# A change to a kernel

A Trainium2 kernel in raw Bass. Each change is traced through the code before it is run; then its result is given, and at the end why.

## The inputs

From the reference program:

~~~python
kernel_name = 'mk_metaformer_d1_conv_nhwc256_r4_9af472'
~~~

The reference program's inputs, by name, type and shape:

~~~text
x: float32 [2, 32, 32, 64]
L0_conv_W_prep: float32 [64, 1280]
L0_conv_b_prep: float32 [1280]
L0_conv_intrinsic: float32 [8, 15, 15, 65]
L0_conv_W_fin: float32 [256, 64]
L0_conv_b_fin: float32 [64]
L0_ffn_Wr: float32 [64, 8]
L0_ffn_br: float32 [8]
L0_ffn_ln_g: float32 [8, 64]
L0_ffn_ln_b: float32 [8, 64]
L0_ffn_W1: float32 [8, 64, 256]
L0_ffn_b1: float32 [8, 256]
L0_ffn_W2: float32 [8, 256, 64]
L0_ffn_b2: float32 [8, 64]
~~~

## The kernel

This version passes the check below. Parts that the changes do not touch are left out, as marked.

~~~python
from contextlib import ExitStack
import concourse.bass as bass
from concourse import mybir
F32 = mybir.dt.float32
F32R = mybir.dt.float32r
I32 = mybir.dt.int32
BF16 = mybir.dt.bfloat16
ALU = mybir.AluOpType
ACT = mybir.ActivationFunctionType
AX = mybir.AxisListType
P = 128
C = 64
NH, HD = 8, 32
WH = 8
WT = WH * WH
NW = 32
NPAIR = NW // 2
NG = NPAIR // 4
TOK = NW * WT
SIDE = 2 * WH - 1
NREL = SIDE * SIDE
NE, HID = 8, 256
EPS_C, EPS_T, EPS_S = 1e-6, 1e-5, 1e-5
QN, Q, K_, KM, V = range(5)
LAG = 16
# ... lines 26 to 43 stand in the diff
        plan += [(u, b, r) for u, b, r in pe_steps(step)]
    return plan
# ... lines 46 to 53 stand in the diff
                s += [(("v", t + 2), 6, 1), (("v", t + 3), 7, 1)]
    if 1 <= t <= NPAIR:
        s.append((("o", t - 1), 2 + (t - 1) % 2, 1))
    if 2 <= t <= NPAIR + 1 and (t - 2) % 4 == 3:
        s.append((("ss", (t - 2) // 4), 4, 1))
    def late(lag, *uses):
        j, r = divmod(t - lag, 4)
# ... lines 61 to 68 stand in the diff
    product = [(("e", u - 1), 5 - (u - 1) % 2, 1)] if 1 <= u <= 4 * NG else []
    gates = [(("gb", u - 1), 7, 1)] if 1 <= u <= 4 * NG else []
    s += product + gates if u < 4 * NG else gates + product
    return s + late(11, (("y",), 6)) + late(6, (("st",), 6)) + late(14, (("x2",), 6)) + late(LAG + 5, (("out",), 6))
def metaformer_kernel(nc, x, W_prep, b_prep, rel, rel0, W_fin, b_fin, Wr, br, ln_g, ln_b, W1, b1,
                      W2, b2, out):
    before, at_fill, at_drain = {}, {}, {}
    fills, drains = [0] * 8, [0] * 8
    open_part = {}
    for use, bank, readers in make_plan():
        if readers == 0:
            if bank not in open_part:
                open_part[bank] = drains[bank]
            before[use] = (bank, open_part[bank])
            continue
        before[use] = (bank, open_part.pop(bank, drains[bank]))
# ... lines 85 to 87 left out
    with ExitStack() as ctx:
        sem = lambda name: ctx.enter_context(nc.semaphore(name))
        bank_filled = [sem(f"bank{b}_filled") for b in range(8)]
        bank_drained = [sem(f"bank{b}_drained") for b in range(8)]
        PS = [ctx.enter_context(nc.psum_tensor(f"PS{b}", [P, 512], F32)) for b in range(8)]
        def filled(*use):
            return bank_filled[at_fill[use][0]], at_fill[use][1]
        def drained(*use):
            return bank_drained[at_drain[use][0]], at_drain[use][1]
# ... lines 97 to 108 left out
        XR = sb("XR", [P, NPAIR, C])
        W2s = sb("W2s", [P, 16, C])
        XF = sb("XF", [P, NW, WT])
# ... lines 112 to 124 left out
        LNG = sb("LNG", [P, NE])
        LNB = sb("LNB", [P, NE])
# ... lines 127 to 129 left out
        MV = sb("MV", [P, NPAIR, 2])
        RZ = sb("RZ", [P, 3, NG, 4])
        NHALF = sb("NHALF", [P, 32])
        BNS = sb("BNS", [P, 4, 6])
# ... lines 134 to 141 left out
        late = [cursor[0]]
        TMG = sb("TMG", [P, 16, 512])
        WS = sb("WS", [C, 1024], at=sq_at)
        WT_ = sb("WT_", [P, 4, 2, 2, C], at=sq_at)
        REL = sb("REL", [P, 2, 2, NREL], at=sq_at)
        RB = sb("RB", [P, NREL], at=sq_at)
        TAM = sb("TAM", [P, SLOT, SIDE, SIDE], at=sq_at)
        BPS = sb("BPS", [P, SLOT], at=sq_at)
        VE = sb("VE", [P, NPAIR], at=sq_at)
        RS = sb("RS", [P, NPAIR], at=sq_at)
        RA = sb("RA", [P, NPAIR], at=sq_at)
        BNX = sb("BNX", [P, NPAIR, 6], at=sq_at)
        WARM = sb("WARM", [P, 1], at=sq_at)
        NB = sb("NB", [P, NPAIR], at=sq_at)
# ... lines 156 to 164 left out
        PX = sb("PX", [P, 4, NE], at=late)
        M1 = sb("M1", [P, 4], at=late)
        AR = sb("AR", [P, 4, NE], at=late)
        PG = [sb(f"PG{n}", [P, 4, NE], at=late) for n in range(2)]
# ... lines 169 to 171 left out
        PR = sb("PR", [P, 4, NE], at=late)
# ... lines 173 to 177 left out
        BV = [sb(f"BV{n}", [P, 2, 4, 2, HD + 1]) for n in range(4)]
        early, w_at = [cursor[0]], [cursor[0]]
        XN = sb("XN", [P, NPAIR, 2, C], at=early)
        TAN = sb("TAN", [P, SLOT, SIDE, SIDE], at=early)
        AT = sb("AT", [P, SLOT, C], at=early)
# ... lines 183 to 197 left out
        lnb_in = sem("lnb_in")
        b1_in = sem("b1_in")
        reln_in = sem("reln_in")
        relm_in = sem("relm_in")
        rel0_in = sem("rel0_in")
        small_in = sem("small_in")
        moved_out = sem("moved_out")
        hop_added = sem("hop_added")
        moved_in = sem("moved_in")
        w1r_in = sem("w1r_in")
        result_out = sem("result_out")
        dve_step = sem("dve_step")
# ... lines 210 to 215 stand in the diff
        rsc_ready = sem("rsc_ready")
        rz_ready = sem("rz_ready")
        bp_in = sem("bp_in")
# ... lines 219 to 225 stand in the diff
        wrr_ready = sem("wrr_ready")
        z2_ready = sem("z2_ready")
        x2hi_ready = sem("x2hi_ready")
        arg_ready = sem("arg_ready")
        tanh_ready = sem("tanh_ready")
        gates_ready = sem("gates_ready")
        gates_wide = sem("gates_wide")
# ... lines 233 to 238 left out
        def twice(x):
            return x.unsqueeze(1).to_broadcast([P, 2, C])
        block = ctx.enter_context(nc.Block())
        @block.sync
        def _(sp):
            for j in range(2):
                sp.dma_start(XR[:, 4 * j:4 * j + 4, :], x[:, 4 * j:4 * j + 4, :]).then_inc(x_in[j], 16)
            sp.dma_start(WS[:, :], W_prep[:, 0:V * 256]).then_inc(wprep_in, 16)
            sp.dma_start(REL[:, 1, :, :], rel[:, 1, :, :]).then_inc(relm_in, 16)
            sp.dma_start(REL[:, 0, :, :], rel[:, 0, :, :]).then_inc(reln_in, 16)
# ... lines 249 to 259 left out
            for tile in range(16):
                sp.wait_ge(*drained("m", tile))
                sp.dma_start(moved[P * tile:P * tile + P, :], TMG[:, tile, :]).then_inc(moved_out, 16)
            sp.wait_ge(moved_out, 16 * 16)
            rows = moved.rearrange("(i w) f -> i w f", w=NW)
            for k in range(NPAIR // 2):
# ... lines 266 to 268 left out
            sp.wait_ge(*filled("score", NPAIR // 2 - 1))
            for half in range(2):
                if half:
                    sp.wait_ge(w1l_ready, 4)
                for d in range(2):
                    sp.dma_start(W1R[d * C:d * C + C, :, :], W1[:, 4 * half:4 * half + 4, :]).then_inc(w1r_in, 16)
            for j in range(NG):
# ... lines 276 to 282 stand in the diff
            def step(ins):
                n[0] += 1
                ins.then_inc(pool_step, 1)
                pool.wait_ge(pool_step, n[0])
# ... lines 287 to 297 stand in the diff
            step(pool.memset(CEN[0:C, 0:C], -1.0 / WT))
            step(pool.memset(CEN[C:P, C:P], -1.0 / WT))
# ... lines 300 to 320 stand in the diff
            step(pool.memset(ONES2[:, :], 0.0))
            step(pool.memset(ONES2[0:C, 0:1], 1.0))
            step(pool.memset(ONES2[C:P, 1:2], 1.0))
            step(pool.memset(TRI[:, :, :], 1.0))
            pool.affine_select(out=TRI[:, :, :], in_=TRI[:, :, :], compare_op=ALU.is_gt, fill=0.0, base=0,
                               pattern=[[1, NE], [-1, NE]], channel_multiplier=0).then_inc(consts_ready, 1)
            for m, v in enumerate(BV):
                step(pool.memset(v[:, :, :, :, :], 0.0))
                step(pool.memset(v[0:C, :, :, 0, HD:HD + 1], 1.0))
                pool.memset(v[C:P, :, :, 1, HD:HD + 1], 1.0).then_inc(bv_zeroed, 1)
# ... lines 331 to 337 stand in the diff
                                ALU.add).then_inc(hop_added, 1)
            def widen(j, ep):
                if j >= 1:
                    pool.wait_ge(*filled("gb", 4 * j - 4 + ep))
                G.tensor_copy(PW[:, ep, :, :, :], PG[j % 2][:, :, 2 * ep:2 * ep + 2].unsqueeze(3)
                              .to_broadcast([P, 4, 2, C])).then_inc(gates_wide, 1)
            for t in range(NPAIR + 13):
                j, r = divmod(t - 6, 4)
                if r == 0 and 0 <= j < NG:
                    pool.wait_ge(*drained("st", j))
                    vb = VB[:, :, :, :].rearrange("p q h g -> p (q h g)")
                    step(G.tensor_scalar(vb, vb, 0.0, 1.0 / (WT - 1), ALU.max, ALU.mult))
                    step(G.tensor_scalar(vb, vb, EPS_S, None, ALU.add))
                    if j >= 1:
                        pool.wait_ge(on_ready, 4 * j)
                    G.tensor_tensor(RSC[:, :, :, :].rearrange("p q h g -> p (q h g)"), vb, NHALF[:, :],
                                    ALU.pow).then_inc(rsc_ready, 1)
                j, r = divmod(t - 16, 4)
                if r == 0 and 0 <= j < NG:
                    if j == 0:
                        pool.wait_ge(*drained("score", NPAIR - 1))
                    pool.wait_ge(gates_ready, j + 1)
                    widen(j, 0)
                j, r = divmod(t - 12, 4)
                if r == 0 and 0 <= j < NG:
# ... lines 363 to 365 left out
                    work = RZ[:, 2, j, :]
                    step(G.tensor_scalar(work, v, EPS_T, None, ALU.add))
                    G.tensor_tensor(r1, work, NHALF[:, 0:4], ALU.pow).then_inc(rz_ready, 1)
# ... lines 369 to 372 left out
                    G.tensor_tensor(r2, work, NHALF[:, 0:4], ALU.pow).then_inc(rz_ready, 1)
                    pool.wait_ge(rz_ready, 3 * j + 2)
                    G.tensor_tensor(work, work, r2, ALU.mult).then_inc(rz_ready, 1)
# ... lines 376 to 381 left out
        def _(pe):
            def begin(*use):
                bank, count = before[use]
                if count:
                    pe.wait_ge(bank_drained[bank], count)
                return PS[bank]
            def end(ins, *use):
                ins.then_inc(bank_filled[at_fill[use][0]], 1)
            def shift_bias():
                begin("b1", 0)
                begin("b1", 1)
                for e in range(4):
                    for c in range(2):
                        for r in range(2):
                            rows = slice(C * r, C * r + C)
                            m = nc.tensor.matmul(PS[4 + r][:, 2 * e + c:2 * e + c + 1],
                                                 W1E[rows, e * HID + c * P:e * HID + c * P + P],
                                                 LNB[rows, 4 * r + e:4 * r + e + 1], start=True, stop=True)
                            if (e, c) == (3, 1):
                                end(m, "b1", r)
            def weights():
# ... lines 403 to 415 stand in the diff
                for g in range(2):
                    for h in range(4):
                        rows = slice(HD * h, HD * h + HD)
                        ps = begin(kind, h) if g == 0 else PS[before[(kind, h)][0]]
                        m = nc.tensor.matmul(ps[:, g * NREL:g * NREL + NREL],
                                             WT_[rows, KM if n else QN, g, :, :].rearrange("p d c -> p (d c)"),
                                             REL[rows, n, g, :], start=True, stop=(n == 1))
                        if n == 1 and g == 1:
                            end(m, kind, h)
                    for h in range(4 if n == 0 else 0):
                        rows = slice(HD * h, HD * h + 2)
                        ps = PS[before[(kind, h)][0]]
                        m = nc.tensor.matmul(ps[:, g * NREL:g * NREL + NREL], SEL[rows, g, :], RB[rows, :],
                                             start=False, stop=True)
                        if g == 1:
                            end(m, kind, h)
            def products():
                for g in range(2):
                    for h in range(4):
                        rows = slice(HD * h, HD * h + HD)
                        ps = begin("a", h) if g == 0 else PS[4 + h]
                        m = nc.tensor.matmul(ps[:, g * C:g * C + C], WT_[rows, Q, g, :, :].rearrange("p d c -> p (d c)"),
# ... lines 438 to 440 left out
            def pattern(kind, m):
                mem = TAM if kind == "m" else TAN
                for r in range(2):
                    begin(kind, 2 * m + r)
                for u in range(4):
                    for r in range(2):
                        token = 4 * (2 * m + r) + u
                        ty, tx = divmod(token, WH)
                        rows = slice(C * r, C * r + C)
                        window = mem[rows, :, WH - 1 - ty:2 * WH - 1 - ty, WH - 1 - tx:2 * WH - 1 - tx]
                        last = nc.tensor.matmul(PS[before[(kind, 2 * m + r)][0]][32 * u:32 * u + 32, :],
                                                XF[rows, :, token], window, start=True, stop=True)
                        if u == 3:
                            end(last, kind, 2 * m + r)
            def mixed_keys(m):
                for r in range(2):
                    begin("yk", 2 * m + r)
                for a in range(2):
                    for r in range(2):
                        part, slot = divmod(2 * m + r, SLOT)
# ... lines 461 to 463 left out
                        last = nc.tensor.matmul(PS[bank][C * a:C * a + C, :], AT[rows, slot, :],
# ... lines 465 to 467 left out
            def turned(tile):
                pe.wait_ge(*drained("n", tile))
# ... lines 470 to 480 left out
            def values(t):
                for a in range(2):
                    begin("v", t + a)
                for b in range(2):
                    for g in range(2):
                        for a in range(2):
                            rows = slice(C * a, C * a + C)
                            lo = (2 * (t + a) + b) * WT
                            m = nc.tensor.matmul(PS[6 + a][C * g:C * g + C, b * P:b * P + P], XC[rows, lo:lo + WT],
# ... lines 490 to 492 left out
            def scores(t):
                for n in range(SLOT * (t // 8), SLOT * (t // 8) + SLOT):
                    pe.wait_ge(*drained("yk", n))
                for a in range(2):
                    begin("score", t + a)
                for b in range(2):
                    for g in range(2):
                        for a in range(2):
                            rows = slice(C * a, C * a + C)
                            dst = PS[a][C * g:C * g + C, :].rearrange("p (h b o) -> p h b o", h=4, b=2)[:, :, b, :]
                            m = nc.tensor.matmul(dst, XF[rows, 2 * (t + a) + b, :],
                                                 Y[rows, 4 * g:4 * g + 4, t // 2, C * b:C * b + C],
                                                 start=True, stop=True)
# ... lines 506 to 547 stand in the diff
                centred(j)
# ... lines 549 to 554 stand in the diff
            values(0)
            scores(0)
            for tile in range(16):
                turned(tile)
            def weighted(t):
                pe.wait_ge(*drained("score", t))
                pe.wait_ge(*drained("v", t))
# ... lines 562 to 585 left out
            def down(u):
                ep = u % 4
                ps = begin("e", u)
                for c in range(2):
                    pe.wait_ge(*drained("h", 4 * u + 2 * c))
                    pe.wait_ge(*drained("h", 4 * u + 2 * c + 1))
# ... lines 592 to 596 left out
            for t in range(LAG + 4 * NG + 2):
                for use, _, _ in pe_steps(t):
# ... lines 599 to 613 left out
                    elif kind == "st":
                        pe.wait_ge(*drained("ss", a))
# ... lines 616 to 629 left out
                    elif kind == "y":
                        if a == 0:
                            pe.wait_ge(small_in, 16 * N_SMALL)
                        pe.wait_ge(*drained("on", a, 1))
# ... lines 634 to 639 left out
                    elif kind == "lg":
                        if a == 0:
                            pe.wait_ge(wrr_ready, 1)
                        pe.wait_ge(*drained("x2", a))
                        ps = begin("lg", a)
                        for q in range(4):
                            lo = (4 * a + q) * P
# ... lines 647 to 656 left out
                    elif kind == "gb":
                        pe.wait_ge(gates_wide, a + 1)
# ... lines 659 to 663 left out
                    elif kind == "h":
# ... lines 665 to 667 left out
                        if a % 16 == 0:
                            pe.wait_ge(*drained("x2", a // 16))
# ... lines 670 to 672 left out
                    elif kind == "out":
                        last = a == NG - 1
                        pe.wait_ge(gate_done, 3 * a + (2 if last else 3))
                        ps = begin("out", a)
                        for src in [AC[a % 2], GM] if last else [AC[a % 2]]:
                            if src is GM:
                                pe.wait_ge(*drained("e", 4 * NG - 1))
# ... lines 680 to 687 left out
        def copy_table(engine, copy, kind, h):
            engine.wait_ge(*filled(kind, h))
            bank = before[(kind, h)][0]
            src = PS[bank][:, 0:2 * NREL].rearrange("p (g r) -> p g r", g=2)
            if kind == "tn":
                src = src[:, :, ::-1]
            if kind == "tn":
                dst = TAN[:, 2 * h:2 * h + 2, :, :].rearrange("p g y x -> p g (y x)")
            else:
                dst = TAM[:, :, :, :].rearrange("p (g h) y x -> p g h (y x)", g=2)[:, :, h, :]
            copy(dst, src).then_inc(bank_drained[bank], 1)
        def copy_moved(engine, copy, tile):
            b = before[("m", tile)][0]
            engine.wait_ge(*filled("m", tile))
            copy(TMG[:, tile, :], PS[b][:, :]).then_inc(bank_drained[b], 1)
        def store_turn(engine, copy, tile):
            b = before[("n", tile)][0]
            engine.wait_ge(*filled("n", tile))
            copy(TNT[:, tile, :], PS[b][:, :]).then_inc(bank_drained[b], 1)
        def store_keys(engine, copy, n):
            part, slot = divmod(n, SLOT)
            bank = before[("yk", n)][0]
            engine.wait_ge(*filled("yk", n))
            copy(Y[:, slot, 4 * part:4 * part + 4, :].rearrange("p k o -> p (k o)"), PS[bank][:, :])\
                .then_inc(bank_drained[bank], 1)
        @block.scalar
        def _(act):
            A = nc.scalar.activation
# ... lines 716 to 748 stand in the diff
                          PS[4 + h][:, 0:P].rearrange("p (g c) -> p g c", g=2),
# ... lines 750 to 763 stand in the diff
                else:
                    act.wait_ge(*filled("o", tv - 4))
                b = 6 + tv % 2
                act.wait_ge(*filled("v", tv))
                for g in range(2):
                    last = A(BV[tv % 4][g * C:g * C + C, :, :, g, 0:HD].rearrange("p b h d -> p (b h) d"),
                             PS[b][g * C:g * C + C, 0:256].rearrange("p (n d) -> p n d", d=HD), ACT.Copy)
                last.then_inc(bank_drained[b], 1)
# ... lines 772 to 781 stand in the diff
                ep = u % 4
                c, d = divmod(r, 2)
                col = 2 * (2 * ep + d) + c
                act.wait_ge(*filled("h", n))
                if n >= 8:
                    act.wait_ge(*filled("e", u - 2))
                b = n % 4
                A(HR[n % 8][:, :], PS[b][:, :], ACT.Gelu, bias=B1P[:, col:col + 1]).then_inc(bank_drained[b], 1)
            def high_half(t):
                j, r = divmod(t - 14, 4)
                if r == 0 and 0 <= j < NG:
                    act.wait_ge(*filled("x2", j))
                    b = before[("x2", j)][0]
                    A(X2[:, 512 * j:512 * j + 512], PS[b][:, :], ACT.Copy).then_inc(x2hi_ready, 1)
            def output_transposed(t):
                j, r = divmod(t - 10, 4)
                if r == 0 and 0 <= j < NG:
                    for half in range(2):
                        act.wait_ge(*filled("on", j, half))
                        b = before[("on", j, half)][0]
                        if half == 0 and j >= 1:
                            act.wait_ge(*filled("y", j - 1))
                        A(ONT[:, 2 * half:2 * half + 2, :, :].rearrange("p q g o -> p (q g o)"), PS[b][:, :],
                          ACT.Copy).then_inc(bank_drained[b], 1)
            def router_tanh(t):
                j, r = divmod(t - 16, 4)
                if r == 0 and 0 <= j < NG:
                    act.wait_ge(arg_ready, j + 1)
                    A(PX[:, :, :], AR[:, :, :], ACT.Tanh).then_inc(tanh_ready, 1)
            for t in range(LAG + 4 * NG + 1):
                if t < NPAIR:
                    for tv in range(t + 2, min(t + 4, NPAIR)) if t % 2 == 0 else ():
                        value_copies(tv)
                    act.wait_ge(*drained("score", t))
                    A(SQ[:, t, :], SR[t % 3][:, :], ACT.Square).then_inc(sq_ready, 1)
                if 1 <= t <= NPAIR:
# ... lines 818 to 820 left out
                    act.wait_ge(*filled("o", a))
                    A(OR[:, a % 8, :, :, :].rearrange("p h w d -> p (h w d)"), PS[2 + a % 2][:, 0:264],
                      ACT.Copy).then_inc(bank_drained[2 + a % 2], 1)
                if 5 <= t and (t - 5) % 4 == 0 and (t - 5) // 4 < NG:
                    j = (t - 5) // 4
                    if j >= 1:
                        act.wait_ge(*filled("st", j - 1))
                    act.wait_ge(*filled("ss", j))
                    A(SSB[:, :], PS[4][:, :], ACT.Copy).then_inc(bank_drained[4], 1)
# ... lines 830 to 833 left out
                for e in weight_steps(t):
                    if e % 4 == 0:
                        act.wait_ge(w1r_in, 32 * (e // 4 + 1))
                    A(W1H[:, e * HID:e * HID + HID], W1R[:, e % 4, :], ACT.Copy,
                      scale=LNG[:, e:e + 1]).then_inc(w1h_ready, 1)
                u = t - LAG
                if 0 <= u < 4 * NG:
                    if u == 0:
                        act.wait_ge(*filled("score", NPAIR - 1))
                        act.wait_ge(*drained("b1", 0))
                        act.wait_ge(*drained("b1", 1))
                    for n in range(4 * u, 4 * u + 4):
                        hidden_act(n)
                if t >= LAG:
                    output_transposed(t)
                    router_tanh(t)
                if 1 <= u <= 4 * NG:
                    if u >= 3:
                        act.wait_ge(*drained("e", u - 3))
                    act.wait_ge(*filled("gb", u - 1))
                    A(GB[(u - 1) % 2][:, :], PS[7][:, :], ACT.Copy).then_inc(bank_drained[7], 1)
                if t >= LAG:
                    high_half(t)
        @block.vector
        def _(dve):
            n = [0]
            def step(ins):
                n[0] += 1
# ... lines 862 to 873 stand in the diff
                step(last)
                for q in range(4):
                    last = V_.bn_aggr(MV[:, 4 * j + q, :], BNS[:, q, :])
                return last
            def normalise(dst, xin, root, j):
                for q in range(4):
                    last = V_.tensor_scalar(dst(q), xin(q), MV[:, 4 * j + q, 0:1], root(q), ALU.subtract, ALU.mult)
                return last
            for j in range(NG):
# ... lines 883 to 916 stand in the diff
                dve.wait_ge(*filled("xc", j))
                V_.tensor_copy(XC[:, 512 * j:512 * j + 512], PS[j][:, :]).then_inc(bank_drained[j], 1)
            dve.wait_ge(b1_in, 16)
            for r in range(2):
# ... lines 921 to 936 stand in the diff
                j, r = divmod(t - 6, 4)
                if r == 0 and 0 <= j < NG:
                    q0 = (4 * j) % 8
                    dve.wait_ge(*drained("o", 4 * j + 3))
                    sums = OR[:, q0:q0 + 4, :, :, HD].rearrange("p q h w -> p q (h w)")
                    step(V_.scalar_tensor_tensor(out=VA[:, :, :, :].rearrange("p q h w -> p q (h w)"), in0=sums,
                                                 scalar=-1.0 / WT, in1=sums, op0=ALU.mult, op1=ALU.mult))
                    if j >= 1:
                        dve.wait_ge(rsc_ready, j)
                    dve.wait_ge(*filled("st", j))
                    b = before[("st", j)][0]
                    ss = PS[b][:, :].rearrange("p (h q r) -> p q h r", h=4, q=4)[:, :, :, 0:2]
                    V_.tensor_tensor(VB[:, :, :, :], ss, VA[:, :, :, :], ALU.add).then_inc(bank_drained[b], 1)
            for t in range(LAG + 4 * NG + 3):
                u = t - LAG - 2
                if 0 <= u < 4 * NG:
                    j, ep = divmod(u, 4)
                    if ep == 0 and j >= 2:
                        dve.wait_ge(*filled("out", j - 2))
                    dve.wait_ge(*drained("gb", u))
                    dve.wait_ge(*filled("e", u))
# ... lines 958 to 963 left out
                    ins.then_inc(bank_drained[b], 1)
                    if ep and u < 4 * NG - 1:
                        dve.wait_ge(*drained("e", u))
                        V_.tensor_tensor(AC[j % 2][:, :], AC[j % 2][:, :], GM[:, :], ALU.add).then_inc(gate_done, 1)
                j, r = divmod(t - LAG - 6, 4)
                if r == 0 and 0 <= j < NG:
                    y = XR[:, 4 * j:4 * j + 4, :]
                    dve.wait_ge(*filled("out", j))
                    parts = PS[6][:, :].rearrange("p (q d c) -> p q d c", q=4, d=2)
                    step(V_.tensor_tensor(y, parts[:, :, 0, :], y, ALU.add))
                    V_.tensor_tensor(y, parts[:, :, 1, :], y, ALU.add).then_inc(bank_drained[6], 1)
                if t < NPAIR:
                    if t >= 3:
                        dve.wait_ge(*filled("o", t - 3))
                        dve.wait_ge(sq_ready, t - 2)
                    dve.wait_ge(*filled("score", t))
                    V_.tensor_tensor(SR[t % 3][:, :].rearrange("p (h b o) -> p h b o", h=4, b=2),
                                     PS[t % 2][:, :].rearrange("p (h b o) -> p h b o", h=4, b=2),
                                     SCN[:, t, :, :, :].rearrange("p b h o -> p h b o"),
                                     ALU.add).then_inc(bank_drained[t % 2], 1)
                score_variance(t)
                for e in weight_steps(t - 1):
                    dve.wait_ge(w1h_ready, e + 1)
                    cols = slice(e * HID, e * HID + HID)
                    V_.scalar_tensor_tensor(out=W1L[:, cols], in0=W1R[:, e % 4, :], scalar=LNG[:, e:e + 1],
                                            in1=W1H[:, cols].bitcast(F32), op0=ALU.mult,
                                            op1=ALU.subtract).then_inc(w1l_ready, 1)
                j, r = divmod(t - 9, 4)
                if r == 0 and 0 <= j < NG:
                    q0 = (4 * j) % 8
                    dve.wait_ge(rsc_ready, j + 1)
                    if j >= 1:
                        dve.wait_ge(*filled("on", j - 1, 0))
                        dve.wait_ge(*filled("on", j - 1, 1))
                    for q in range(4):
                        V_.tensor_tensor(ON[:, q, :, :, :].rearrange("p w h d -> p h w d"),
# ... lines 1000 to 1012 stand in the diff
                    dve.wait_ge(*filled("y", j))
                    b = before[("y", j)][0]
                    V_.tensor_tensor(x1, PS[b][:, 0:256].rearrange("p (q c) -> p q c", q=4), x1,
# ... lines 1016 to 1021 stand in the diff
                    step(normalise(lambda q: Z[:, q, :], lambda q: XR[:, 4 * j + q, :],
                                   lambda q: RZ[:, 0, j, q:q + 1], j))
                    dve.wait_ge(rz_ready, 3 * j + 2)
                    if j >= 1:
                        dve.wait_ge(*filled("x2", j - 1))
                    V_.tensor_tensor(Z2[:, :, :, :], Z[:, :, :].unsqueeze(2).to_broadcast([P, 4, 2, C]),
                                     RZ[:, 1, j, :].unsqueeze(2).unsqueeze(3).to_broadcast([P, 4, 2, C]),
                                     ALU.mult).then_inc(z2_ready, 1)
                j, r = divmod(t - 14, 4)
                if r == 0 and 0 <= j < NG:
                    dve.wait_ge(x2hi_ready, j + 1)
                    lo = X2[C:P, 512 * j:512 * j + 512]
                    b = before[("x2", j)][0]
                    V_.tensor_tensor(lo, PS[b][C:P, :], lo.bitcast(F32), ALU.subtract).then_inc(bank_drained[b], 1)
                j, r = divmod(t - 15, 4)
                if r == 0 and 0 <= j < NG:
                    dve.wait_ge(*filled("lg", j))
                    b = before[("lg", j)][0]
                    parts = PS[b][:, 0:64].rearrange("p (q k e) -> p q k e", q=4, k=2)
                    step(V_.tensor_copy(LG[:, :, :], parts[:, :, 0, :]))
                    V_.tensor_tensor(LG[:, :, :], LG[:, :, :], parts[:, :, 1, :], ALU.add)\
                        .then_inc(bank_drained[b], 1)
                    dve.wait_ge(*drained("lg", j))
# ... lines 1045 to 1100 left out
~~~

## The check

Each version is built for the chip and then run in the instruction-level simulator with its race detector on. The run must end, and the outputs must be finite and agree with the reference within bounds. A version can fail by a data race, a semaphore race, a deadlock, NaN or inf, wrong values, a read of memory that it has not written, or a refusal by the build. The simulator fills memory that was never written with NaN and refuses most reads of bytes that still belong to an earlier tile.

## Change 1, to the kernel above

~~~diff
--- before.py
+++ after.py
@@ -26,18 +26,19 @@
 SLOT = 8
 def make_plan():
     plan = [(("wt",), 6, 1)] + [(("tm", h), h, 1) for h in range(4)]
-    plan += [(("tn", h), (4, 5, 7, 6)[h], 1) for h in range(4)]
-    plan += [(("xt", j), j, 1) for j in range(NG)]
+    plan += [(("xt", j), (4, 5, 7, 0)[j], 1) for j in (0, 2, 1, 3)]
     for m in range(8):
         plan += [(("m", 2 * m + r), 2 * (m % 2) + r, 1) for r in range(2)]
-        if m == 3:
+        if m == 1:
+            plan += [(("tn", h), 4 + h, 1) for h in range(4)]
+        if m == 4:
             plan += [(("a", h), 4 + h, 1) for h in range(4)]
-    for m in range(8):
-        plan += [(("n", 2 * m + r), 2 * (m % 2) + r, 1) for r in range(2)]
     for m in range(8):
         plan += [(("yk", 2 * m + r), 4 + 2 * (m % 2) + r, 1) for r in range(2)]
     plan += [(("xc", j), j, 1) for j in range(NG)]
     plan += [(("b1", r), 4 + r, 1) for r in range(2)]
+    for m in range(8):
+        plan += [(("n", 2 * m + r), 2 * (m % 2) + r, 1) for r in range(2)]
     plan += [(("v", 0), 6, 1), (("v", 1), 7, 1), (("score", 0), 0, 1), (("score", 1), 1, 1)]
     plan += [(("s", tile), 2 + tile % 4, 1) for tile in range(16)]
     for step in range(LAG + NG * 4 + 2):
@@ -46,8 +47,6 @@
 def pe_steps(t):
     s = []
     if t < NPAIR:
-        if t % 4 == 2 and t >= 6:
-            s.append((("st", (t - 6) // 4), 5, 1))
         if t % 2 == 0:
             s += [(("score", t), 0, 1), (("score", t + 1), 1, 1)] if t else []
             if t + 2 < NPAIR:
@@ -61,8 +60,8 @@
         return [((use[0], j) + use[1:], bank, 1) for use, bank in uses] if r == 0 and 0 <= j < NG else []
     u = t - LAG
     if u < 0:
-        return s + late(10, (("on", 0), 4), (("on", 1), 7)) + late(14, (("x2",), 5)) \
-            + late(11, (("y",), 4)) + late(15, (("lg",), 5))
+        return s + late(10, (("on", 0), 4), (("on", 1), 7)) + late(6, (("st",), 5)) \
+            + late(14, (("x2",), 4)) + late(11, (("y",), 4)) + late(15, (("lg",), 5))
     if u < 4 * NG:
         s += [(("h", 4 * u + k), k, 1) for k in range(4)]
     s += late(10, (("on", 0), 7), (("on", 1), 6)) + late(15, (("lg",), 6))
@@ -210,6 +209,7 @@
         pool_step = sem("pool_step")
         consts_ready = sem("consts_ready")
         bps_ready = sem("bps_ready")
+        wt_ready = sem("wt_ready")
         sel_ready = sem("sel_ready")
         bv_zeroed = sem("bv_zeroed")
         mv_ready = sem("mv_ready")
@@ -219,7 +219,8 @@
         rx_ready = sem("rx_ready")
         xn_ready = sem("xn_ready")
         xn2_ready = sem("xn2_ready")
-        xn3_ready = sem("xn3_ready")
+        mvx_ready = sem("mvx_ready")
+        rs_ready = sem("rs_ready")
         sq_ready = sem("sq_ready")
         on_ready = sem("on_ready")
         wrh_ready = sem("wrh_ready")
@@ -276,7 +277,7 @@
                 sp.wait_ge(*drained("out", j))
                 sp.dma_start(out[:, 4 * j:4 * j + 4, :], XR[:, 4 * j:4 * j + 4, :]).then_inc(result_out, 16)
             sp.wait_ge(result_out, 16 * NG)
-        NDVE = 2
+        HOPS = (1, 4, 7, 10)
         @block.gpsimd
         def _(pool):
             n = [0]
@@ -287,11 +288,6 @@
             step(pool.memset(IDN[:, :], 0.0))
             pool.affine_select(out=IDN[:, :], in_=IDN[:, :], compare_op=ALU.not_equal, fill=1.0, base=0,
                                pattern=[[-1, P]], channel_multiplier=1).then_inc(consts_ready, 1)
-            for h in range(4):
-                pool.dma_start(RB[HD * h:HD * h + 2, :], rel0.rearrange("(g h) r -> h g r", g=2)[h])\
-                    .then_inc(rel0_in, 16)
-            for r in range(2):
-                pool.dma_start(LNB[C * r:C * r + C, :], ln_b).then_inc(lnb_in, 16)
             G = nc.gpsimd
             pool.wait_ge(consts_ready, 1)
             step(pool.memset(CEN[:, :], 0.0))
@@ -300,21 +296,22 @@
             pool.tensor_tensor(CEN[:, :], CEN[:, :], IDN[:, :], ALU.add).then_inc(consts_ready, 1)
             pool.wait_ge(bp_in, 16)
             G.tensor_scalar(BPS[:, :], BP[:, 0:SLOT], 1.0 / C, None, ALU.mult).then_inc(bps_ready, 1)
+            step(pool.memset(NHALF[:, :], -0.5))
             step(G.tensor_tensor(S2[:, :], IDN[:, 0:2], IDN[:, HD:HD + 2], ALU.add))
             for h in range(2, 4):
                 step(G.tensor_tensor(S2[:, :], S2[:, :], IDN[:, HD * h:HD * h + 2], ALU.add))
             G.tensor_scalar(SEL[:, :, :], S2[:, :].unsqueeze(2).to_broadcast([P, 2, P]), 1.0 / C, None,
                             ALU.mult).then_inc(sel_ready, 1)
-            step(pool.memset(NHALF[:, :], -0.5))
-            pool.wait_ge(rx_ready, 1)
-            for q in range(12, NPAIR):
-                last = G.tensor_scalar(XN[:, q, :, :], twice(XR[:, q, :]), RS[:, q:q + 1], NB[:, q:q + 1],
-                                       ALU.mult, ALU.add)
-            last.then_inc(xn3_ready, 1)
+            for part, cols in enumerate((slice(0, 12), slice(12, NPAIR))):
+                pool.wait_ge(mvx_ready, part + 1)
+                step(G.tensor_scalar(VE[:, cols], MV[:, cols, 1], 0.0, EPS_C, ALU.max, ALU.add))
+                step(G.tensor_scalar(RA[:, cols], MV[:, cols, 0], -1.0, None, ALU.mult))
+                G.tensor_tensor(RS[:, cols], VE[:, cols], NHALF[:, cols], ALU.pow).then_inc(rs_ready, 1)
+                pool.wait_ge(rs_ready, part + 1)
+                G.tensor_tensor(NB[:, cols], RA[:, cols], RS[:, cols], ALU.mult).then_inc(rx_ready, 1)
             pool.wait_ge(small_in, 16 * N_SMALL)
-            pool.wait_ge(xn_ready, NDVE)
-            pool.wait_ge(xn2_ready, 1)
-            pool.wait_ge(xn3_ready, 1)
+            pool.wait_ge(xn_ready, 3)
+            pool.wait_ge(xn2_ready, 2)
             nc.gpsimd.tensor_tensor(XR[:, :, :], XR[:, :, :], BFB[:, :].unsqueeze(1).to_broadcast([P, NPAIR, C]),
                                     ALU.add).then_inc(xb_ready, 1)
             pool.wait_ge(xb_ready, 1)
@@ -331,7 +328,7 @@
                 pool.wait_ge(bv_zeroed, m + 1)
             pool.wait_ge(moved_in, N_MOVED)
             for k in range(4):
-                tile = 4 * k + 2
+                tile = HOPS[k]
                 part = SCN[:, :, :, :, 4 * tile:4 * tile + 4].rearrange("p t b h u -> p (t b) h u")
                 pool.wait_ge(*drained("s", tile))
                 G.tensor_tensor(part, HOP[k % 2][:, :].rearrange("p (h u w) -> p w h u", h=4, u=4), part,
@@ -403,13 +400,14 @@
                 ps = begin("wt")
                 nc.tensor.matmul(ps[:, :], IDN[:, :], BPS[:, :].unsqueeze(2).to_broadcast([P, SLOT, C]),
                                  start=True, stop=False)
+                warm(7)
                 pe.wait_ge(wprep_in, 16)
                 for n_ in range(SLOT):
                     m = nc.tensor.matmul(ps[:, n_ * C:n_ * C + C], WS[:, n_ * P:n_ * P + P], CEN[0:C, 0:C],
                                          start=False, stop=(n_ == SLOT - 1))
                 end(m, "wt")
-            def warm():
-                for _ in range(8):
+            def warm(times):
+                for _ in range(times):
                     nc.tensor.matmul(PS[7][:, 0:P], IDN[:, :], IDN[:, :], start=True, stop=True)
             def table(kind):
                 n = 0 if kind == "tn" else 1
@@ -506,42 +504,44 @@
                             if b + g == 2:
                                 end(m, "score", t + a)
             pe.wait_ge(consts_ready, 1)
-            warm()
+            warm(8)
             pe.wait_ge(consts_ready, 2)
             pe.wait_ge(bps_ready, 1)
             weights()
+            warm(3)
             pe.wait_ge(relm_in, 16)
-            pe.wait_ge(*drained("wt"))
+            pe.wait_ge(wt_ready, 1)
             table("tm")
-            pe.wait_ge(reln_in, 16)
-            pe.wait_ge(rel0_in, 16 * 4)
-            pe.wait_ge(sel_ready, 1)
-            table("tn")
-            for j in range(NG):
-                if j < NDVE:
+            for j in (0, 2, 1, 3):
+                if j < 2:
                     pe.wait_ge(xn_ready, j + 1)
-                elif j == 2:
-                    pe.wait_ge(xn2_ready, 1)
                 else:
-                    pe.wait_ge(xn3_ready, 1)
+                    pe.wait_ge(xn2_ready, j - 1)
+                if j == 3:
+                    pe.wait_ge(xn_ready, 3)
                 ps = begin("xt", j)
                 for n in range(4):
                     m = nc.tensor.transpose(ps[:, n * P:n * P + P],
                                             XN[:, 4 * j + n, :, :].rearrange("p d c -> p (d c)"), IDN[:, :])
                 end(m, "xt", j)
+            for h in range(4):
+                pe.wait_ge(*drained("tm", h))
             for j in range(NG):
                 pe.wait_ge(*drained("xt", j))
             for m in range(8):
                 pattern("m", m)
-                if m == 3:
+                if m == 1:
+                    pe.wait_ge(*drained("wt"))
+                    pe.wait_ge(reln_in, 16)
+                    pe.wait_ge(rel0_in, 16 * 4)
+                    pe.wait_ge(sel_ready, 1)
+                    table("tn")
+                if m == 4:
                     products()
             for h in range(4):
                 pe.wait_ge(*drained("a", h))
             for h in range(4):
                 pe.wait_ge(*drained("tn", h))
-            pe.wait_ge(moved_out, 16 * 16)
-            for m in range(8):
-                pattern("n", m)
             for m in range(8):
                 mixed_keys(m)
             for j in range(NG):
@@ -549,6 +549,8 @@
             pe.wait_ge(w1e_in, 32)
             pe.wait_ge(lnb_in, 32)
             shift_bias()
+            for m in range(8):
+                pattern("n", m)
             pe.wait_ge(wv_in, 32)
             for j in range(NG):
                 pe.wait_ge(*drained("xc", j))
@@ -716,33 +718,41 @@
             act.dma_start(BP[:, :], b_prep).then_inc(bp_in, 16)
             for j in range(2, NG):
                 act.dma_start(XR[:, 4 * j:4 * j + 4, :], x[:, 4 * j:4 * j + 4, :]).then_inc(x_in[j], 16)
+            for h in range(4):
+                act.dma_start(RB[HD * h:HD * h + 2, :], rel0.rearrange("(g h) r -> h g r", g=2)[h])\
+                    .then_inc(rel0_in, 16)
+            for r in range(2):
+                act.dma_start(LNB[C * r:C * r + C, :], ln_b).then_inc(lnb_in, 16)
             act.wait_ge(x_in[0], 16)
             A(WARM[:, :], XR[:, 0, 0:1], ACT.Gelu)
             def act_copy(dst, src):
                 return A(dst, src, ACT.Copy)
             act.wait_ge(*filled("wt"))
-            for d in range(2):
-                last = A(WT_[:, :, :, d, :], PS[6][:, :].rearrange("p (k g c) -> p k g c", k=4, g=2), ACT.Copy)
-            last.then_inc(bank_drained[6], 1)
-            act.wait_ge(rx_ready, 1)
-            for j in range(2, 3):
-                for n in range(4 * j, 4 * j + 4):
-                    last = A(XN[:, n, :, :], twice(XR[:, n, :]), ACT.Identity,
-                             scale=RS[:, n:n + 1], bias=NB[:, n:n + 1])
+            def weight_copies(lo, hi):
+                for d in range(2):
+                    last = A(WT_[:, lo:hi, :, d, :], PS[6][:, P * lo:P * hi].rearrange("p (k g c) -> p k g c", g=2, c=C),
+                             ACT.Copy)
+                return last
+            weight_copies(KM, KM + 1).then_inc(wt_ready, 1)
+            for part, qs in enumerate(((8, 9, 10, 11), (12, 13))):
+                act.wait_ge(rx_ready, part + 1)
+                for q in qs:
+                    last = A(XN[:, q, :, :], twice(XR[:, q, :]), ACT.Identity, scale=RS[:, q:q + 1], bias=NB[:, q:q + 1])
                 last.then_inc(xn2_ready, 1)
-            for h in range(4):
+            for h in range(2):
                 copy_table(act, act_copy, "tm", h)
-            for j in (1, 3):
+            for j in (2, 3):
+                b = before[("xt", j)][0]
                 act.wait_ge(*filled("xt", j))
-                b = before[("xt", j)][0]
                 A(XF[:, 8 * j:8 * j + 8, :].rearrange("p w o -> p (w o)"), PS[b][:, :], ACT.Copy,
                   bias=1.0).then_inc(bank_drained[b], 1)
+            weight_copies(QN, KM).then_inc(bank_drained[6], 1)
             for tile in range(0, 16, 2):
                 copy_moved(act, act_copy, tile)
                 if tile == 2:
                     for h in range(4):
                         copy_table(act, act_copy, "tn", h)
-                if tile == 6:
+                if tile == 8:
                     for h in range(4):
                         act.wait_ge(*filled("a", h))
                         A(AT[:, :, :].rearrange("p (g h) c -> p g h c", g=2)[:, :, h, :],
@@ -750,14 +760,14 @@
                           ACT.Copy).then_inc(bank_drained[4 + h], 1)
             act.wait_ge(small_in, 16 * N_SMALL)
             A(WRR[:, 0, :], WRs[:, :], ACT.Copy).then_inc(wrh_ready, 1)
-            act.wait_ge(moved_out, 16 * 16)
-            for tile in range(0, 16, 2):
-                store_turn(act, act_copy, tile)
             for m in range(8):
                 store_keys(act, act_copy, 2 * m)
             for j in range(0, NG, 2):
                 act.wait_ge(*filled("xc", j))
                 A(XC[:, 512 * j:512 * j + 512], PS[j][:, :], ACT.Copy).then_inc(bank_drained[j], 1)
+            act.wait_ge(moved_out, 16 * 16)
+            for tile in range(0, 16, 2):
+                store_turn(act, act_copy, tile)
             def value_copies(tv):
                 if tv < 4:
                     act.wait_ge(bv_zeroed, tv + 1)
@@ -772,10 +782,10 @@
             value_copies(0)
             value_copies(1)
             for k in range(4):
-                b = before[("s", 4 * k + 2)][0]
+                b = before[("s", HOPS[k])][0]
                 if k >= 2:
                     act.wait_ge(hop_added, k - 1)
-                act.wait_ge(*filled("s", 4 * k + 2))
+                act.wait_ge(*filled("s", HOPS[k]))
                 A(HOP[k % 2][:, :], PS[b][:, :], ACT.Copy).then_inc(bank_drained[b], 1)
             def hidden_act(n):
                 u, r = divmod(n, 4)
@@ -862,12 +872,6 @@
                 ins.then_inc(dve_step, 1)
                 dve.wait_ge(dve_step, n[0])
             V_ = nc.vector
-            def inverse_root(y, v, work):
-                step(V_.tensor_scalar(y.bitcast(I32), v.bitcast(I32), -0.5, float(0x5F3759DF), ALU.mult, ALU.add))
-                for _ in range(3):
-                    step(V_.scalar_tensor_tensor(out=work, in0=y, scalar=-0.5, in1=y, op0=ALU.mult, op1=ALU.mult))
-                    step(V_.tensor_tensor(work, work, v, ALU.mult))
-                    step(V_.scalar_tensor_tensor(out=y, in0=work, scalar=1.5, in1=y, op0=ALU.add, op1=ALU.mult))
             def moments(xin, j):
                 for q in range(4):
                     last = V_.bn_stats(BNS[:, q, :], xin[:, q, :])
@@ -883,34 +887,28 @@
                 dve.wait_ge(x_in[j], 16)
                 for q in range(4 * j, 4 * j + 4):
                     last = V_.bn_stats(BNX[:, q, :], XR[:, q, :])
-            step(last)
-            for q in range(NPAIR):
-                last = V_.bn_aggr(MV[:, q, :], BNX[:, q, :])
-            step(last)
-            step(V_.scalar_tensor_tensor(out=VE[:, :], in0=MV[:, :, 1], scalar=EPS_C, in1=MV[:, :, 1], op0=ALU.add,
-                                         op1=ALU.max))
-            inverse_root(RS[:, :], VE[:, :], RA[:, :])
-            V_.scalar_tensor_tensor(out=NB[:, :], in0=MV[:, :, 0], scalar=-1.0, in1=RS[:, :], op0=ALU.mult,
-                                    op1=ALU.mult).then_inc(rx_ready, 1)
-            for j in range(NDVE):
+                step(last)
                 for q in range(4 * j, 4 * j + 4):
+                    last = V_.bn_aggr(MV[:, q, :], BNX[:, q, :])
+                if j >= 2:
+                    last.then_inc(mvx_ready, 1)
+            for part, qs in enumerate(((0, 1, 2, 3), (4, 5, 6, 7), (14, 15))):
+                dve.wait_ge(rs_ready, 1 if part < 2 else 2)
+                for q in qs:
                     last = V_.scalar_tensor_tensor(out=XN[:, q, :, :], in0=twice(XR[:, q, :]), scalar=MV[:, q, 0:1],
                                                    in1=RS[:, q:q + 1].unsqueeze(2).to_broadcast([P, 2, C]),
                                                    op0=ALU.subtract, op1=ALU.mult)
                 last.then_inc(xn_ready, 1)
-            for j in (0, 2):
+            for h in range(2, 4):
+                copy_table(dve, V_.tensor_copy, "tm", h)
+            for j in (0, 1):
                 dve.wait_ge(*filled("xt", j))
-                b = before[("xt", j)][0]
-                V_.tensor_scalar(XF[:, 8 * j:8 * j + 8, :].rearrange("p w o -> p (w o)"), PS[b][:, :], 1.0, None,
-                                 ALU.add)\
-                    .then_inc(bank_drained[b], 1)
+                V_.tensor_scalar(XF[:, 8 * j:8 * j + 8, :].rearrange("p w o -> p (w o)"), PS[4 + j][:, :], 1.0, None,
+                                 ALU.add).then_inc(bank_drained[4 + j], 1)
             for tile in range(1, 16, 2):
                 copy_moved(dve, V_.tensor_copy, tile)
             dve.wait_ge(wrh_ready, 1)
             V_.tensor_tensor(WRR[:, 1, :], WRs[:, :], WRR[:, 0, :].bitcast(F32), ALU.subtract).then_inc(wrr_ready, 1)
-            dve.wait_ge(moved_out, 16 * 16)
-            for tile in range(1, 16, 2):
-                store_turn(dve, V_.tensor_copy, tile)
             for m in range(8):
                 store_keys(dve, V_.tensor_copy, 2 * m + 1)
             for j in range(1, NG, 2):
@@ -921,16 +919,21 @@
                 dve.wait_ge(*filled("b1", r))
                 V_.tensor_tensor(B1P[:, 8 * r:8 * r + 8], PS[4 + r][:, 0:8], B1[:, 8 * r:8 * r + 8],
                                  ALU.add).then_inc(bank_drained[4 + r], 1)
+            dve.wait_ge(moved_out, 16 * 16)
+            for tile in range(1, 16, 2):
+                store_turn(dve, V_.tensor_copy, tile)
             dve.wait_ge(moved_in, N_MOVED)
             for tile in range(16):
-                if tile % 4 == 2:
+                if tile in HOPS:
                     continue
                 b = before[("s", tile)][0]
                 dve.wait_ge(*filled("s", tile))
                 part = SCN[:, :, :, :, 4 * tile:4 * tile + 4].rearrange("p t b h u -> p (t b) h u")
                 V_.tensor_tensor(part, PS[b][:, :].rearrange("p (h u w) -> p w h u", h=4, u=4), part,
                                  ALU.add).then_inc(bank_drained[b], 1)
+            dve.wait_ge(*drained("s", 12))
             dve.wait_ge(*drained("s", 13))
+            dve.wait_ge(*drained("s", 14))
             dve.wait_ge(*drained("s", 15))
             dve.wait_ge(hop_added, 4)
             def score_variance(t):
@@ -1000,13 +1003,6 @@
                                          OR[:, q0 + q, :, :, 0:HD],
                                          RSC[:, q, :, :].unsqueeze(3).to_broadcast([P, 4, 2, HD]),
                                          ALU.mult).then_inc(on_ready, 1)
-                j, r = divmod(t - 16, 4)
-                if r == 0 and 0 <= j < NG:
-                    dve.wait_ge(tanh_ready, j + 1)
-                    if j >= 2:
-                        dve.wait_ge(gates_wide, 4 * j - 4)
-                    V_.scalar_tensor_tensor(out=PG[j % 2][:, :, :], in0=PX[:, :, :], scalar=1.0, in1=PR[:, :, :],
-                                            op0=ALU.add, op1=ALU.mult).then_inc(gates_ready, 1)
                 j, r = divmod(t - 12, 4)
                 if r == 0 and 0 <= j < NG:
                     x1 = XR[:, 4 * j:4 * j + 4, :]
@@ -1016,6 +1012,13 @@
                                      ALU.add).then_inc(bank_drained[b], 1)
                     dve.wait_ge(*drained("y", j))
                     moments(x1, j).then_inc(mv_ready, 1)
+                j, r = divmod(t - 16, 4)
+                if r == 0 and 0 <= j < NG:
+                    dve.wait_ge(tanh_ready, j + 1)
+                    if j >= 2:
+                        dve.wait_ge(gates_wide, 4 * j - 4)
+                    V_.scalar_tensor_tensor(out=PG[j % 2][:, :, :], in0=PX[:, :, :], scalar=1.0, in1=PR[:, :, :],
+                                            op0=ALU.add, op1=ALU.mult).then_inc(gates_ready, 1)
                 j, r = divmod(t - 13, 4)
                 if r == 0 and 0 <= j < NG:
                     dve.wait_ge(rz_ready, 3 * j + 1)
~~~

### Trace

**1. Inventory, in diff order.**
- Plan: `xt` moves to banks 4,5,7,0 in order 0,2,1,3. `tn` goes to 4+h after m=1, `a` comes after m=4, and `n` comes after `b1`.
- `pe_steps`: `st` (bank 5) joins the `late` list, and `x2` moves from bank 5 to 4 for u<0.
- Semaphores: `wt_ready`, `mvx_ready` and `rs_ready` are new; `xn3_ready` is removed.
- `HOPS=(1,4,7,10)` replaces tiles 2,6,10,14.
- Pool: the RB/LNB DMAs leave, and Pool now computes VE, RA, RS and NB.
- PE: extra `warm`, a new transpose order, `tn` after m=1, products after m=4, `n` after `shift_bias`; its `moved_out` wait is removed.
- ACT: receives the RB/LNB DMAs, splits WT_ copies, writes XN 8-13, and drains tm 0,1 and xt 2,3.
- DVE: moments per quarter, XN 0-7 and 14,15, tm 2,3, xt 0,1; `store_turn` moves later, the end waits are s 12..15, and the PG block moves after y.

**2. Moments.** For each j, DVE runs four `bn_stats`, `step(last)`, then four `bn_aggr`. `last.then_inc(mvx_ready, 1)` fires for j=2 (value 1) and j=3 (value 2). Is MV 0..7 covered at value 1? The ScalarE/VectorE queues are strict FIFO per the Trainium skill (PSUM page), but that page does not make a reader safe without a wait. Here two later `step` waits separate those aggregates from the j=2 ones, so value 1 covers columns 0:12.

**3. Pool chain.** Part 0 uses columns 0:12, part 1 columns 12:16. VE and RA each pass through `step`, NHALF is memset through `step` first, and NB follows `pool.wait_ge(rs_ready, part + 1)`. All operands are small SBUF slices; `pow` and `max` already run on Pool. Every Pool read-after-write has its wait.

**4. XN.** DVE waits `rs_ready` 1 for q 0..7 and 2 for q 14,15; this passes through Pool's `mvx_ready` wait, so its own MV scalars have landed. ACT waits `rx_ready` 1 for q 8..11 and 2 for q 12,13. PE waits: xt0 `xn_ready`≥1, xt2 `xn2_ready`≥1, xt1 `xn_ready`≥2, xt3 `xn2_ready`≥2 and `xn_ready`≥3. All 16 columns are covered. Pool's `XR +=` waits 3 and 2, which covers every XR reader, including the earlier WARM read on ACT.

**5. Weights.** WT_ has k=4 with QN=0, Q=1, K_=2, KM=3. `weight_copies(3,4)` reads PS[6] columns 384:512, and `weight_copies(0,3)` reads 0:384; with g=2, c=64 the k counts are 1 and 3. `tm` reads only KM after `wt_ready`. Could `tn` or products read QN or Q too soon? PE executes `pe.wait_ge(*drained("wt"))` at m=1 before both. The bank 6 refill by tn2 also starts after that. `warm(7)` sits inside the open bank 6 group but writes bank 7, so it cannot clear the group's bits.

**6. Early banks.**
- Bank 0: tm0, xt3, m0... `begin("xt",3)` waits tm0's drain (ACT).
- Bank 4: xt0 (DVE drains), tn0, a0, yk0. Bank 5: xt1 likewise. `PS[4+j]` for j=0,1 matches the plan.
- Bank 7: warm writes, then xt2, all on PE, then an ACT drain.
- Bank 2: tm2 (DVE), m2 (ACT). The m2 fill waits for the DVE increment, so increments are ordered.

TAM completeness formerly came through bank waits; now the four `drained("tm", h)` waits give it.

**7. Early cycle test.** ACT order: wt, KM, XN, tm0-1, xt2, xt3, WT_ 0:3, tiles 0,2, tn, tiles 4,6,8, a, tile 10... PE: xt, m0, m1, tn, m2, m3, m4, a, m5... DVE: XN, tm2-3, xt0-1, odd tiles. ACT at tn needs PE's tn, which needs the WT_ copy already issued. ACT at a needs m4 done and products, which wait for tn drains already issued. No cycle.

**8. RB/LNB on the ACT queue.** These are plain copies. Would HWDGE reject a cast? RB and LNB use the same default `sb` as WS and REL, which SP already loads. Counts stay 64 and 32.

**9. Moving `n`.** PE order yk, xc, b1, n equals the plan. Bank parity: n even on ACT, odd on DVE, after xc j on the same parity. `store_turn` on both engines still follows `moved_out` 256. Is anything now unprotected against the outgoing TMG DMA? Y and XC are written before that wait. Their declarations are left out; no printed line places them over TMG. TAN lives longer: does W1E's load hit it? That load's line is left out. If it is in the SP block before the `moved` loop, the old code, whose PE waited on `moved_out` before `n`, already had it precede the TAN reads. `turned` still waits `drained("n", tile)`.

**10. HOPS.** Banks are 2+tile%4: tile 1→3, 4→2, 7→5, 10→4. ACT, Pool and DVE's skip all use HOPS. k=2 waits `hop_added` 1 before reusing HOP[0]; k=3 waits 2. DVE adds the other twelve tiles, waits drains 12..15, and `hop_added` 4 covers Pool. Bank 3 sequence 1 (ACT), 5, 9, 13 (DVE) is serialised by PE `begin`. Is there a cycle? ACT hop 7 needs Pool's tile 1, which needs only ACT's first copy and `moved_in`. Closed.

**11. Steady plan.** `late(6)` gives st at t=6,10,14, the same trips as before, but after `on`. At t=10, on(0,1) in bank 7 waits v13, drained by ACT t=10 after `filled("o", 9)`; o9 precedes `on` in the PE list. DVE's `score_variance(10)` waits st1, while on(0) needs DVE only from t=9. No cycle.

At t=14: on(1,0) bank 4, on(1,1) bank 7, st(2) bank 5, x2(0) bank 4. The new dependency is x2(0) waiting for ACT's drain of on(1,0). ACT's lines for t<LAG (830-833) are left out; with `output_transposed` before `high_half`, as in the printed t≥LAG order, it closes. The reverse order would block.

At t=15, y(1) waits x2(0)'s DVE drain at t=14; lg(0) bank 5 waits st(2)'s drain. ss(3) at t=17 waits y(1), drained by DVE at t=16.

**12. PG move.** At t=16 DVE does y(1) and moments, then waits `tanh_ready` 1. y(1) was filled at PE t=15, independent of the gates. At t=24, y(3) was issued at t=23 and `gates_wide` 4 belongs to j=0. The same buffers are used with the same waits.

**13. Weighing.** No fault is found in the printed lines. The riskiest new items are x2(0) in bank 4 behind on(1,0), closed by `begin("x2")` if ACT keeps its printed order, and Y/XC written before `moved_out`, whose placement is not printed. The new statistics chain closes on `pool.wait_ge(mvx_ready, part + 1)` and `dve.wait_ge(rs_ready, ...)`. The forecast is a pass.

Verdict before the run: it passes the check (chance of passing: 79 in 100).

### Result

The version passed the check. It also gave the right result on a Trainium2 chip.

## Why change 1 passed

A near version deadlocked:

~~~text
DeadlockException: Deadlock detected!
simulate(): machine quiescent with 20 timeline(s) still parked — deadlock:
  core 0 I-1361: parked on SemWait { wait: SyncWait { sync_type: semaphore, id: 113, ant_name: Some("bank5_drained"), wait_mode: sem_ge_imm, wait_value: Some(15), wait_reg: None }, receive_overhead_ns: 29 }
  core 0 I-218: parked on SemWait { wait: SyncWait { sync_type: semaphore, id: 114, ant_name: Some("bank6_drained"), wait_mode: sem_ge_imm, wait_value: Some(21), wait_reg: None }, receive_overhead_ns: 0 }
[cut]
~~~

From that version to this one:

~~~diff
--- before.py
+++ after.py
@@ -52,6 +52,4 @@
             if t + 2 < NPAIR:
                 s += [(("v", t + 2), 6, 1), (("v", t + 3), 7, 1)]
-    if t < LAG and t % 4 == 2 and t >= 14:
-        s.append((("x2", (t - 14) // 4), 5, 1))
     if 1 <= t <= NPAIR:
         s.append((("o", t - 1), 2 + (t - 1) % 2, 1))
@@ -64,5 +62,5 @@
     if u < 0:
         return s + late(10, (("on", 0), 4), (("on", 1), 7)) + late(6, (("st",), 5)) \
-            + late(11, (("y",), 4)) + late(15, (("lg",), 5))
+            + late(14, (("x2",), 4)) + late(11, (("y",), 4)) + late(15, (("lg",), 5))
     if u < 4 * NG:
         s += [(("h", 4 * u + k), k, 1) for k in range(4)]
~~~

The easiest place to break was trip t=14. There DVE runs `score_variance(t)`, which does `dve.wait_ge(*filled("st", j))` for st(2), before its own block that drains x2(0).

The near version put x2(0) in bank 5 ahead of st(2), also in bank 5. So `begin` for st(2) needed x2(0)'s drain, while DVE would not reach that drain until st(2) was filled: a cycle.

The message fits. Bank 5 drains count xt 1, tn 1, a 1, yk 4, b1 1, s 4, st(0) and st(1) 2: 14. x2(0) is the 15th, so `bank5_drained` ≥ 15 is st(2)'s wait. I-1361 is likely that PE wait. Bank 6's 21st drain is out(0), so I-218 is likely SP's `sp.wait_ge(*drained("out", j))`, a follower.

Here `late(6, (("st",), 5)) + late(14, (("x2",), 4))` issues st(2) first and needs only drain 14. x2(0) follows on(1,0) in bank 4; it completed in the run. In the kernel before change 1 x2(0) also used bank 5, but st(2) headed the step.

The rule comes from the code: a bank's next fill waits for its previous user's drain, and PE and DVE each wait in program order. The version also gave the right result on the chip.

The trace in hindsight. Step 11 decided it: it traced st in the late list and x2(0) in bank 4, and found no cycle as long as ACT keeps its printed order. It tested x2(0) only against on(1,0)'s ACT drain. It never noted that DVE waits for st(2) before draining x2(0), which is what the near version violates.

Step 2 is false: "two later `step` waits separate those aggregates from the j=2 ones". Each trip has one `step(last)`, so columns 4:8 have one between, and only 0:4 have two. One still suffices to order them.

Step 11 rested on left-out ACT lines and step 9 on left-out declarations and loads. The pass settles both for the simulator, and the chip run gave the right result.

To carry over. When a fill is moved within a matmul engine's step list or to another PSUM bank, check that each fill's preceding user of that bank is drained before the draining engine waits for the new fill.
